# A change to a kernel

A Trainium2 kernel in raw Bass. Each change is traced through the code before it is run; then its result is given, and at the end why.

## The inputs

The reference program's inputs, by name, type and shape:

~~~text
L0_attn_hidden_states: float32 [1, 1024, 512]
L0_attn_Wq: float32 [4096, 512]
L0_attn_bq: float32 [4096]
L0_attn_Wk: float32 [1024, 512]
L0_attn_bk: float32 [1024]
L0_attn_Wv: float32 [1024, 512]
L0_attn_bv: float32 [1024]
L0_attn_Wo: float32 [512, 4096]
L0_attn_M: float32 [8, 128, 128]
L0_attn_z: float32 [8, 128]
L0_ffn_ln_w: float32 [512]
L0_ffn_gate_w: float32 [1792, 512]
L0_ffn_up_w: float32 [1792, 512]
L0_ffn_down_w: float32 [512, 1792]
L1_attn_Wqkv: float32 [512, 544]
L1_attn_Wo: float32 [512, 512]
L1_ffn_base_W: float32 [512, 512]
L1_ffn_gate_W: float32 [28, 512]
L1_ffn_lora_A: float32 [28, 8, 512]
L1_ffn_lora_B: float32 [28, 512, 8]
~~~

## The kernel

This version passes the check below. Parts that the changes do not touch are left out, as marked.

~~~python
from contextlib import ExitStack
import numpy as np
import concourse.bass as bass
from concourse import mybir
F32 = mybir.dt.float32
F32R = mybir.dt.float32r
BF16 = mybir.dt.bfloat16
U32 = mybir.dt.uint32
ALU = mybir.AluOpType
ACT = mybir.ActivationFunctionType
X = mybir.AxisListType.X
P = 128
S = 1024
HID = 512
NT = S // P
KC = HID // P
BANK = 512
LN_EPS = 1e-5
H0, D0, G0 = 8, 128, 4
DEN_EPS = 1e-6
INNER = 1792
NJ = INNER // P
RMS_EPS = 1e-5
HALF = 4
WCH = 2 * KC * P + HID
GW, UW, DW = 0, KC * P, 2 * KC * P
RAW_BUFS = 3
WBUFS = 3
WO_BUFS = 6
HEADS_AT = (0, 2, 5, 8)
FOLD_BANKS = (4, 5, 7, 4, 5, 7, 5, 7)
H1, D1 = 32, 16
PAIRS = H1 // 2
SCALE = float(D1) ** -0.5
BIAS_ROWS = 6
PD = 2 * D1
LOW, HIGH2, BIAS_AT = 32, 64, 96
STK = BIAS_AT + D1
SPAN = S // 2
CHUNKS = HID // P
CHUNK_ROWS = PAIRS * SPAN * D1 // P
QKV = HID + P
VW = 32
S1_BUFS, S2_BUFS, P_BUFS = 3, 3, 12
LEAD, DELAY = 3, 3
EARLY_THIRD = 12
NE, RANK, SCALING = 28, 8, 2.0
ER = NE * RANK
LG = NE + ER
PHASES = 4
def split12(v):
    v = np.asarray(v, np.float32)
    hi = ((v.view(np.uint32) + np.uint32(0x800)) & np.uint32(0xFFFFF000)).view(np.float32)
    return hi, (v - hi).astype(np.float32)
def constants():
    slopes = ((2.0 ** (-(2.0 ** -2.0))) ** np.arange(1, H1 + 1, dtype=np.float64)).astype(np.float32)
    s_hi, s_lo = split12(slopes)
    pos = np.arange(S, dtype=np.float32)
    a_hi, a_lo = split12(-(s_hi[None, :] * pos[:, None]))
    w0 = -(s_lo[None, :] * pos[:, None])
    b_hi, b_lo = split12(w0)
    one = np.ones((S, 1), np.float32)
    q_bias = np.stack([one * s_hi, a_hi, a_lo, one * s_lo, b_hi, b_lo], -1)
    q_rows = np.zeros((D1, 2, PAIRS, SPAN), np.float32)
    q_rows[:2 * BIAS_ROWS] = q_bias.reshape(2, SPAN, PAIRS, 2 * BIAS_ROWS).transpose(3, 0, 2, 1)
    k_bias = np.stack([pos, one[:, 0], one[:, 0], pos, one[:, 0], one[:, 0]], -1)
    k_rows = np.zeros((D1, 2, S), np.float32)
    for p in range(2):
        k_rows[BIAS_ROWS * p:BIAS_ROWS * (p + 1), p, :] = k_bias.T
    rows = np.concatenate([q_rows[:, h].reshape(P, -1) for h in range(2)], axis=1)
    k_pick = np.zeros((P, 2), np.float32)
    for p, starts in enumerate(((0, LOW, HIGH2), (D1, LOW + D1, HIGH2 + D1))):
        for start in starts:
            k_pick[start:start + D1, p] = 1
    w0 = w0.reshape(NT, P, PAIRS, 2).transpose(1, 0, 3, 2)
    c = np.arange(P)
    later = np.where(c[None, :] > c[:, None], np.float32(-1e30), np.float32(0))
    masks = np.stack([np.eye(P, dtype=np.float32), later, later.T])
    return {
        "c_ident": np.eye(P, dtype=np.float32),
        "c_masks": masks.transpose(1, 0, 2),
        "c_rows": rows,
        "c_krows": k_rows.reshape(2 * D1, 2, SPAN),
        "c_kpick": k_pick,
        "c_w0": w0,
        "c_iota": np.tile(np.arange(NE, dtype=np.float32), (P, 1)),
    }
def score_pieces(t):
    kw = (t + 1) * P
    out = []
    if kw <= BANK:
        n = BANK // kw
        for j in range(0, PAIRS, n):
            out += [(p, j, n, 0, kw, 0) for p in range(2)]
    else:
        rest = kw - BANK
        n = BANK // rest
        for j in range(0, PAIRS, n):
            out += [(p, j + i, 1, 0, BANK, 0) for i in range(n) for p in range(2)]
            out += [(p, j, n, BANK, rest, 1) for p in range(2)]
    return out
def early_maxima_order():
    first = [(0, n) for n in range(len(score_pieces(0)) + 1)]
    second = [(1, n) for n in range(len(score_pieces(1)))]
    third = [(2, n) for n in range(len(score_pieces(2)))]
    turn = (1, len(second))
    return [first[0:2] + second[0:1],
            second[1:4], first[2:4] + second[4:5], second[5:8], first[4:6] + second[8:9],
            second[9:12], first[6:8] + second[12:13], second[13:15], first[8:] + second[15:],
            third[0:3], third[3:6], [turn] + third[6:8], third[8:EARLY_THIRD]]
def row_maxima_order():
    order = sum(early_maxima_order(), [])
    order += [(2, n) for n in range(EARLY_THIRD, len(score_pieces(2)))]
    for t in range(3, NT):
        items = [(t, n) for n in range(len(score_pieces(t)))]
        order += items[:DELAY] + [(t - 1, len(score_pieces(t - 1)))] + items[DELAY:]
    order.append((NT - 1, len(score_pieces(NT - 1))))
    return order
def attention_slots():
    slots = [[t, kb, p, None, None, None] for t in range(NT) for p in range(2) for kb in range(t + 1)]
    scores = len(slots)
    for e in range(2 * (NT + 2)):
        slots.append([None, None, None, None, None, e])
    for slot in slots:
        slot[3] = [[] for g in range(4)]
        slot[4] = [[] for g in range(5)]
    start = [t * (t + 1) for t in range(NT)]
    left = row_maxima_order()[len(sum(early_maxima_order(), [])):]
    due = [left.index((t, len(score_pieces(t)))) + 1 if t >= 2 else 0 for t in range(NT)]
    done, credit = 0, 0.0
    for n in range(4 * (start[NT - 1] - LEAD)):
# ... lines 132 to 155 left out
    for t in range(NT):
        for q in range(2):
            slots[start[t] + (q + 1) * (t + 1)][4][3].append((t, f"copy{q}"))
        if t < NT - 1:
            steps = (("turn0", 0, 4), ("norm0", 1, 2), ("turn1", 1, 4), ("norm1", 2, 2), ("turn2", 2, 4),
                     ("high", 3, 1), ("low", 3, 3), ("project0", 4, 0), ("project1", 4, 1), ("project2", 4, 2),
                     ("project3", 4, 3), ("stats", 5, 1), ("apply", 6, 0))
            steps3 = (("stats3", -1, 1), ("norm3", 0, 0), ("turn3", 0, 4), ("high3", 1, 1), ("low3", 1, 3))
        else:
            steps = (("turn0", halfway[t] - enter[t], 4), ("norm0", halfway[t] - enter[t], 4),
                     ("turn1", 0, 4), ("norm1", 0, 4), ("turn2", 2, 0),
                     ("high", 2, 0), ("low", 2, 0), ("project0", 3, 0), ("project1", 3, 0), ("project2", 3, 0),
                     ("project3", 3, 0), ("stats", 3, 0), ("apply", 3, 4))
            steps3 = (("stats3", -2, 4), ("norm3", -1, 4), ("turn3", 0, 4), ("high3", 0, 4), ("low3", 0, 4))
        for step, after, place in steps:
            slots[enter[t] + after][4][place].append((t, step))
        for step, after, place in steps3:
# ... lines 173 to 175 left out
    projected_before = [sum(e < at for e in enter) for at in turn3]
    normed_before = [2 * p + (projected_before[NT - 2] == NT - 1 and p == NT - 1 and halfway[NT - 1] < at)
                     for p, at in zip(projected_before, turn3)]
    return slots, turned3_before, projected_before, normed_before
def build(nc, A, out):
    ctx = ExitStack()
    with ctx:
        def sb(name, shape, dt=F32):
            return ctx.enter_context(nc.sbuf_tensor(name, shape, dt))
        def sem(name):
            return ctx.enter_context(nc.semaphore(name))
        def sems(name, n):
            return [sem(f"{name}{i}") for i in range(n)]
        x = sb("x", [P, NT, HID])
        nx = sb("nx", [P, 2, 2, HID])
# ... lines 191 to 221 left out
        sb("arena", [P, room // 4])
        def at(name, start, kb, shape, dt=F32):
            size = int(np.prod(shape[1:])) * mybir.dt.size(dt)
            assert start + int(kb * kib) + size <= b_at + room, (name, start + kb * kib + size - b_at - room)
            return nc.alloc_sbuf_tensor_at(name, shape, dt, offset=start + int(kb * kib))
        mt_hi = at("mt_hi", b_at, 0, [P, KC, S], F32R)
        mt_lo = at("mt_lo", b_at, 16, [P, KC, S], F32R)
# ... lines 229 to 262 left out
        kv = at("kv", c_at, 64, [P, SPAN])
        qh = at("qh", c_at, 82, [P, CHUNKS, SPAN], F32R)
        ql = at("ql", c_at, 118, [P, CHUNKS, SPAN], F32R)
        rows = at("rows", c_at, 110, [P, 2 * CHUNK_ROWS], F32R)
        k_rows = nt_hi[0:2 * D1].rearrange("r h k n -> r h (k n)")
        wo1_raw = at("wo1_raw", c_at, 66, [P, KC, HID])
        wo1_hi = at("wo1_hi", c_at, 82, [P, KC, HID], F32R)
        wo1_lo = at("wo1_lo", c_at, 90, [P, KC, HID], F32R)
        probs = at("probs", c_at, 98, [P, P_BUFS, BANK])
        o_sb = at("o_sb", c_at, 122, [P, 2, BANK])
        we_raw = at("we_raw", c_at, 64, [P, 2, HID + LG])
# ... lines 274 to 277 left out
        attn = nx[:, 1, 0, :]
        at_hi, at_lo = nt_hi[:, 0], nt_lo[:, 0]
        delta3 = at("delta3", c_at, 110, [P, 2, HID])
        psum = ctx.enter_context(nc.psum_tensor("psum", [P, 8, BANK], F32))
        TR = [psum[:, b, :] for b in (6, 7, 6, 4)]
        Q0, SIGT, Y0 = psum[:, 0:2, :], psum[:, 2:4, :], [psum[:, 4, :], psum[:, 5, :]]
        FOLD = [psum[:, b, :] for b in FOLD_BANKS]
        GATE, UP, Y1 = psum[:, 0, :], psum[:, 1, :], psum[:, 2:6, :]
        QP, KVP, VT = [psum[:, 0, :], psum[:, 1, :]], [psum[:, 7, :], psum[:, 4, :]], psum[:, 5, :]
        S1 = [psum[:, b, :] for b in (2, 3, 7)]
        S2 = [psum[:, b, :] for b in (0, 1, 6)]
        S2_LAST = [psum[:, b, :] for b in (6, 0, 1, 2, 3)]
        PV, BG = psum[:, 5, :], psum[:, 4, :]
        O3, L3 = [psum[:, b, :] for b in (0, 1, 5, 6)], [psum[:, 2, 0:LG], psum[:, 3, 0:LG]]
        HT = psum[:, 7, 0:2 * P]
        x_in = sems("x_in", NT)
        id_in, bq_in, row_in, m_in, tab_in = map(sem, ("id_in", "bq_in", "row_in", "m_in", "tab_in"))
        row_spread, row_ready = map(sem, ("row_spread", "row_ready"))
        wq_in = sems("wq_in", 2 * KC)
        wo0_in = sems("wo0_in", WO_BUFS)
        wkv_in, wo1_in, lb_in = sem("wkv_in"), sem("wo1_in"), sem("lb_in")
        wf_in, we_in = wq_in[0:RAW_BUFS], wq_in[RAW_BUFS:RAW_BUFS + 2]
        pre_var, pre_rstd, nx_ready, tr_done, nt_hi_ready, nt_ready = (
            sems(n, PHASES) for n in ("pre_var", "pre_rstd", "nx_ready", "tr_done", "nt_hi_ready", "nt_ready"))
        nx_unscaled = sem("nx_unscaled")
        y_done, post_var, post_rstd, delta_ready, x_ready = (
            sems(n, PHASES) for n in ("y_done", "post_var", "post_rstd", "delta_ready", "x_ready"))
        dve_step, pool_step = sem("dve_step"), sem("pool_step")
        mask_ready = sem("mask_ready")
        wq_hi_ready, wq_ready = map(sem, ("wq_hi_ready", "wq_ready"))
        wo_paired, mw_done, mw_hi_ready, mw_ready = map(sem, ("wo_paired", "mw_done", "mw_hi_ready", "mw_ready"))
        q0_done, q0_ready, q0_exp, q0_relu, sig_ready, prod_ready, den_ready, sig_scaled = map(
            sem, ("q0_done", "q0_ready", "q0_exp", "q0_relu", "sig_ready", "prod_ready", "den_ready", "sig_scaled"))
        sigt_done, sigt_hi_ready, sigt_ready = map(sem, ("sigt_done", "sigt_hi_ready", "sigt_ready"))
        wf_hi_ready, wf_ready, g_done, u_done, silu_ready, hid_f_ready, hid_hi_ready, hid_ready, down_done = map(
            sem, ("wf_hi_ready", "wf_ready", "g_done", "u_done", "silu_ready", "hid_f_ready", "hid_hi_ready",
                  "hid_ready", "down_done"))
        wkv_hi_ready, wkv_ready, wo1_hi_ready, wo1_ready = map(
            sem, ("wkv_hi_ready", "wkv_ready", "wo1_hi_ready", "wo1_ready"))
        kv_done, kv_copied, k_hi_ready, k_ready, v_turned, v_ready, pads_ready = map(
            sem, ("kv_done", "kv_copied", "k_hi_ready", "k_ready", "v_turned", "v_ready", "pads_ready"))
        q_done, q_hi_ready, q_low_ready, rows_ready, qrow_in, kt_in = map(
            sem, ("q_done", "q_hi_ready", "q_low_ready", "rows_ready", "qrow_in", "kt_in"))
        q_in = sems("q_in", CHUNKS)
        s1_done, s1_read, shift_ready, shift_t_ready = map(sem, ("s1_done", "s1_read", "shift_ready", "shift_t_ready"))
        shift_in = sems("shift_in", 2)
        s2_done, p_ready, pv_done, o_read = map(sem, ("s2_done", "p_ready", "pv_done", "o_read"))
        bg_o, bg_o_read, bg_a, at_hi_ready, bg_a_read = map(sem, ("bg_o", "bg_o_read", "bg_a", "at_hi_ready", "bg_a_read"))
        we_hi_ready, we_ready, lb_hi_ready, lb_ready = map(sem, ("we_hi_ready", "we_ready", "lb_hi_ready", "lb_ready"))
        l3_done, gap_ready, gap_exp, hs_ready, ht_done, ht_hi_ready, ht_ready = map(
            sem, ("l3_done", "gap_ready", "gap_exp", "hs_ready", "ht_done", "ht_hi_ready", "ht_ready"))
        out_sem = sem("out_sem")
        slots, turned3_before, projected_before, normed_before = attention_slots()
        pieces = [score_pieces(t) for t in range(NT)]
        s1_order = row_maxima_order()
        s1_use = {item: use for use, item in enumerate(s1_order)}
        batch_base = [t * (t + 1) for t in range(NT)]
        early = early_maxima_order()
        last_use = 4 * batch_base[NT - 1]
        def masked_on_dve(t, n):
            q, j, nh, k0, kw, part = pieces[t][n]
            return nh == 1 and k0 + kw == (t + 1) * P
        def s1_bank(use):
            return S1[use % S1_BUFS]
        def s2_bank(use):
            return S2[use % S2_BUFS] if use < last_use else S2_LAST[(use - last_use) % len(S2_LAST)]
        def wo0(h):
            b = h % WO_BUFS
            return wo0_raw[:, b] if b < 4 else wo0_more[b - 4][:]
        def wq_piece(w, i):
            return w[:, i % KC, i // KC * HID:(i // KC + 1) * HID]
        def cols(t):
            return slice(t * P, (t + 1) * P)
        def span(h):
            return slice(h * SPAN, (h + 1) * SPAN)
        def pairs(n):
            return slice(4 * (n % CHUNKS), 4 * (n % CHUNKS) + 4)
        def q_high_of(n):
            return qh[:, n] if n < CHUNKS else mt_hi[:, n % CHUNKS, span(0)]
        def q_low_of(n):
            return ql[:, n] if n < CHUNKS else mt_lo[:, n % CHUNKS, span(0)]
        def tile_transpose(p, t):
            if p in (1, 2):
                return mt_hi[:, :, cols(t)], mt_lo[:, :, cols(t)]
            if p == 3:
                return qt[:, 0:KC, cols(t)], qt[:, KC:2 * KC, cols(t)]
            return nt_hi[:, t % 2], nt_lo[:, t % 2]
        def delta_of(p, t):
            if p == 1 and t % HALF >= 2:
                return nx[:, 1, t % 2, :]
            return (delta3 if p == 3 else delta)[:, t % 2, :]
        def f32(ap):
            return ap.bitcast(F32)
        block = ctx.enter_context(nc.Block())
        @block.sync
        def _(sp):
            def tile_in(t):
                sp.dma_start(x[:, t, :], A["x"][0, cols(t), :]).then_inc(x_in[t], 16)
            def wq_piece_in(i):
                sp.dma_start(wq_piece(wq_raw, i), wq_piece(A["wq"], i)).then_inc(wq_in[i], 16)
            def output_in(h):
                if h >= WO_BUFS:
                    sp.wait_ge(mw_done, h - WO_BUFS + 1)
                sp.dma_start(wo0(h), A["wo0"][h].rearrange("p (g n) -> p g n", g=G0)).then_inc(wo0_in[h % WO_BUFS], 16)
# ... lines 382 to 424 left out
            def bias_rows_in(h):
                if h:
                    sp.wait_ge(qrow_in, 16 * h)
                sp.dma_start(f32(qt[BIAS_AT:BIAS_AT + D1, :, span(h)]),
                             f32(rows[:, h * CHUNK_ROWS:(h + 1) * CHUNK_ROWS])).then_inc(qrow_in, 16)
            def key_rows_in(h):
                sp.wait_ge(k_hi_ready, h + 1)
                if h:
                    sp.wait_ge(kt_in, 16 * h)
                sp.dma_start(f32(kt[BIAS_AT:BIAS_AT + D1, :, span(h)]), f32(k_rows[:, h, :])).then_inc(kt_in, 16)
            def queries_in(n):
                f, rest = n % CHUNKS, (pairs(n), span(n // CHUNKS))
                if n >= CHUNKS:
                    sp.wait_ge(q_in[f], 48)
                sp.wait_ge(q_hi_ready, n + 1)
                sp.dma_start(f32(qt[(slice(0, PD), *rest)]), f32(q_high_of(n))).then_inc(q_in[f], 16)
                sp.dma_start(f32(qt[(slice(HIGH2, HIGH2 + PD), *rest)]), f32(q_high_of(n))).then_inc(q_in[f], 16)
                sp.wait_ge(q_low_ready, n + 1)
                sp.dma_start(f32(qt[(slice(LOW, LOW + PD), *rest)]), f32(q_low_of(n))).then_inc(q_in[f], 16)
            def shift_rows_in(t):
                sp.wait_ge(shift_t_ready, t + 1)
                for p in range(2):
                    for part in range(2):
                        row = BIAS_AT + BIAS_ROWS * p + BIAS_ROWS - 2 + part
                        src = (2 * p + part) * PAIRS
                        sp.dma_start(f32(qt[row:row + 1, :, cols(t)]), f32(shift_t[src:src + PAIRS, t % 2, :]))\
                          .then_inc(shift_in[t % 2], 16)
            bias_rows_in(0)
            key_rows_in(0)
            for n in range(CHUNKS):
                queries_in(n)
            bias_rows_in(1)
# ... lines 457 to 481 left out
        def _(dve):
            steps = [0]
            def link(ins):
                steps[0] += 1
                ins.then_inc(dve_step, 1)
                dve.wait_ge(dve_step, steps[0])
            def stats(kind, i, src, ready):
                link(dve.bn_stats(bn[:, kind, i % NT, :], src))
                link(dve.bn_aggr(mv[:, kind, i, :], bn[:, kind, i % NT, :]))
                v = mv[:, kind, i, 1:2]
                if kind == 0 and i // NT == 1:
                    ins = dve.tensor_scalar(ve[:, kind, i:i + 1], v, 1.0 + RMS_EPS, LN_EPS * RMS_EPS, ALU.mult, ALU.add)
                else:
                    ins = dve.tensor_scalar(ve[:, kind, i:i + 1], v, LN_EPS, None, ALU.add)
                ins.then_inc(ready, 1)
            def pre_stats(p, t):
                if p == 0:
                    dve.wait_ge(x_in[t], 16)
                else:
                    dve.wait_ge(x_ready[p - 1], t + 1)
                stats(0, p * NT + t, x[:, t, :], pre_var[p])
            def pre_norm(p, t):
                i = p * NT + t
                dve.wait_ge(pre_rstd[p], t + 1)
                if t >= 2:
                    dve.wait_ge(tr_done[p], t - 1)
                dve.tensor_scalar(nx[:, int(p == 1), t % 2, :], x[:, t, :], mv[:, 0, i, 0:1], rstd[:, 0, i:i + 1],
                                  ALU.subtract, ALU.mult).then_inc(nx_unscaled if p == 1 else nx_ready[p], 1)
            def pre_lo(p, t):
                hi, lo = tile_transpose(p, t)
                dve.wait_ge(nt_hi_ready[p], t + 1)
                dve.tensor_tensor(lo, TR[p].rearrange("p (k n) -> p k n", k=KC), f32(hi), ALU.subtract)\
                   .then_inc(nt_ready[p], 1)
            def post_stats(p, t, y):
                dve.wait_ge(y_done[p], t + 1)
                stats(1, p * NT + t, y, post_var[p])
            def wq_low(i):
                dve.wait_ge(wq_hi_ready, i + 1)
                dve.tensor_tensor(wq_piece(wq_lo, i), wq_piece(wq_raw, i), f32(wq_piece(wq_hi, i)), ALU.subtract)\
                   .then_inc(wq_ready, 1)
            def mw_low(h):
                dve.wait_ge(mw_hi_ready, h + 1)
                dve.tensor_tensor(mw_lo[:, h, :], FOLD[h], f32(mw_hi[:, h, :]), ALU.subtract).then_inc(mw_ready, 1)
            def q_bias(t):
                dve.wait_ge(q0_done, t + 1)
                if t == 0:
                    dve.wait_ge(row_ready, 1)
                if t:
                    dve.wait_ge(q0_exp, t)
                    dve.wait_ge(q0_relu, t)
                dve.tensor_tensor(q0[:], Q0.rearrange("p a n -> p (a n)"), bq_b[:], ALU.add).then_inc(q0_ready, 1)
            def sigma(t):
                dve.wait_ge(q0_exp, t + 1)
                dve.wait_ge(q0_relu, t + 1)
                if t >= 2:
                    dve.wait_ge(sigt_done, t - 1)
                dve.scalar_tensor_tensor(sig[:, t % 2, :], e0[:], 1.0, q0[:], ALU.min, ALU.add).then_inc(sig_ready, 1)
            def denominator(t):
                dve.wait_ge(prod_ready, t + 1)
                link(dve.tensor_reduce(den[:, t, 0, :], prod[:].rearrange("p (h d) -> p h d", h=H0), X, ALU.add))
                link(dve.tensor_scalar(den[:, t, 1, :], den[:, t, 0, :], DEN_EPS, None, ALU.add))
                dve.reciprocal(den[:, t, 2, :], den[:, t, 1, :]).then_inc(den_ready, 1)
            def sig_low(t):
                dve.wait_ge(sigt_hi_ready, t + 1)
                dve.tensor_tensor(sigt_lo[:], SIGT.rearrange("p a (h n) -> p (a h) n", h=H0 // 2), f32(sigt_hi[:]),
                                  ALU.subtract).then_inc(sigt_ready, 1)
            def hidden(c):
                dve.wait_ge(silu_ready, c + 1)
                dve.wait_ge(u_done, c + 1)
                if c >= 2:
                    dve.wait_ge(hid_ready, c - 1)
                dve.tensor_tensor(hid[:, c % 2, :], silu[:, c % 2, :], UP, ALU.mult).then_inc(hid_f_ready, 1)
            def hidden_low(c):
                dve.wait_ge(hid_hi_ready, c + 1)
                dve.tensor_tensor(hid_lo[:, c % 2, :], hid[:, c % 2, :], f32(hid_hi[:, c % 2, :]), ALU.subtract)\
                   .then_inc(hid_ready, 1)
# ... lines 558 to 596 left out
            def y1(t):
                return Y1[:, t % HALF, :]
# ... lines 599 to 620 left out
            def q_low(n):
                dve.wait_ge(q_hi_ready, n + 1)
                dve.scalar_tensor_tensor(q_low_of(n), QP[n % 2], SCALE, f32(q_high_of(n)), ALU.mult, ALU.subtract)\
                   .then_inc(q_low_ready, 1)
            def k_low(h):
                dve.wait_ge(k_hi_ready, h + 1)
                r = slice(HIGH2, HIGH2 + PD)
                for p in range(2):
                    ins = dve.scalar_tensor_tensor(kt[r, p, span(h)], KVP[h][r, :], kpick[r, p:p + 1],
                                                   f32(kt[r, p, span(h)]), ALU.mult, ALU.subtract)
                ins.then_inc(k_ready, 1)
            def row_maxima(t, n):
                b = t % 2
                use = s1_use[t, n]
                if n < len(pieces[t]):
                    q, j, nh, k0, kw, part = pieces[t][n]
                    dve.wait_ge(s1_done, use + 1)
                    if n == 0 and t >= 2:
                        dve.wait_ge(shift_ready, t - 1)
# ... lines 640 to 647 left out
                    if n < len(pieces[t]) - 1:
                        return
                    dve.wait_ge(s1_read, use + 1)
                    m = rowmax[:, b, 0, :]
                    if (t + 1) * P > BANK:
# ... lines 653 to 659 left out
                else:
                    dve.wait_ge(s1_done, use + 1)
                    if t >= 2:
                        dve.wait_ge(shift_in[b], 64 * (t // 2))
                    dve.tensor_copy(shift_t[:, b, :], s1_bank(use)[0:4 * PAIRS, 0:P]).then_inc(s1_read, 1)
                    dve.wait_ge(s1_read, use + 1)
                    dve.sem_inc(shift_t_ready, 1)
            def early_maxima(place):
                for item in early[place]:
                    row_maxima(*item)
# ... lines 670 to 720 left out
            def gates(t):
                dve.wait_ge(l3_done, t + 1)
                l = logit[:, t % 2, :]
                link(dve.tensor_copy(l, L3[t % 2][:, 0:NE]))
                link(dve.max(top[:, t, :], l))
                dve.tensor_tensor(prob[:, t, 0:1], top[:, t, 1:2], top[:, t, 0:1], ALU.subtract).then_inc(gap_ready, 1)
                link(dve.max_index(topi[:, t, :], top[:, t, :], l))
                link(dve.tensor_copy(top[:, t, 0:2], topi[:, t, 0:2]))
# ... lines 729 to 744 left out
            def h_low(t):
                dve.wait_ge(ht_hi_ready, t + 1)
                dve.tensor_tensor(ht_lo[:, t % 2], HT[0:ER // 2, :].rearrange("p (c n) -> p c n", c=2),
                                  f32(ht_hi[:, t % 2]), ALU.subtract).then_inc(ht_ready, 1)
# ... lines 749 to 776 left out
        def _(act):
            def split_hi(dst, src, sem_, scale=1.0):
                act.activation(dst, src, ACT.Copy, scale=scale).then_inc(sem_, 1)
            def pre_hi(p, t):
                hi, _ = tile_transpose(p, t)
                act.wait_ge(tr_done[p], t + 1)
                if p == 0 and t >= 2:
                    act.wait_ge(q0_done, t - 1)
                split_hi(hi, TR[p].rearrange("p (k n) -> p k n", k=KC), nt_hi_ready[p])
            def post_apply(p, t, y):
                i = p * NT + t
                act.wait_ge(post_rstd[p], t + 1)
                if p == 1:
                    if t >= HALF:
                        act.wait_ge(x_ready[p], t - HALF + 1)
                elif t >= 2:
                    act.wait_ge(x_ready[p], t - 1)
                act.activation(delta_of(p, t), y, ACT.Identity, bias=mv[:, 1, i, 0:1],
                               scale=rstd[:, 1, i:i + 1]).then_inc(delta_ready[p], 1)
            def wq_high(i):
                act.wait_ge(wq_in[i], 16)
                split_hi(wq_piece(wq_hi, i), wq_piece(wq_raw, i), wq_hi_ready)
            def row_out(dst, src, n):
                act.wait_ge(row_spread, n)
                act.activation(dst, src, ACT.Copy).then_inc(row_ready, 1)
# ... lines 802 to 807 left out
            def sig_high(t):
                act.wait_ge(sigt_done, t + 1)
                if t:
                    act.wait_ge(y_done[0], t)
                split_hi(sigt_hi[:], SIGT.rearrange("p a (h n) -> p (a h) n", h=H0 // 2), sigt_hi_ready)
            def weight_hi(c):
                act.wait_ge(wf_in[c % RAW_BUFS], 16 + 16 * (c // RAW_BUFS + 1))
                if c >= WBUFS:
                    act.wait_ge(down_done, c - WBUFS + 1)
                elif c == 0:
                    act.wait_ge(q0_done, NT)
                split_hi(wf_hi[:, c % WBUFS, :], wf_raw[:, c % RAW_BUFS, :], wf_hi_ready)
            def gate_silu(c):
                act.wait_ge(g_done, c + 1)
                if c >= 2:
                    act.wait_ge(hid_f_ready, c - 1)
                act.activation(silu[:, c % 2, :], GATE, ACT.Silu).then_inc(silu_ready, 1)
# ... lines 825 to 833 left out
                def mw_high(h):
                    act.wait_ge(mw_done, h + 1)
                    split_hi(mw_hi[:, h, :], FOLD[h], mw_hi_ready)
# ... lines 837 to 883 left out
            def q_high(n):
                act.wait_ge(q_done, n + 1)
                split_hi(q_high_of(n), QP[n % 2], q_hi_ready, SCALE)
            def keys_values(h):
                act.wait_ge(kv_done, h + 1)
                if h:
                    act.wait_ge(v_turned, h)
                act.activation(kv[:], KVP[h], ACT.Copy).then_inc(kv_copied, 1)
                for p in range(2):
                    r = slice(0, STK)
                    ins = act.activation(kt[r, p, span(h)], KVP[h][r, :], ACT.Copy, scale=kpick[r, p:p + 1])
                ins.then_inc(k_hi_ready, 1)
            def values_in(h):
                act.wait_ge(v_turned, h + 1)
                act.activation(vals[:, HALF * h:HALF * (h + 1), 0:D1],
                               VT.rearrange("p (t n) -> p t n", t=HALF)[:, :, BIAS_AT:BIAS_AT + D1], ACT.Copy)\
                   .then_inc(v_ready, 1)
# ... lines 901 to 936 left out
            def experts(e):
# ... lines 938 to 948 left out
                elif 2 <= i:
                    post_apply(3, i - 2, O3[(i - 2) % 4])
            batch = 0
            for t, kb, p, after, steps_back, e in slots:
                for g in range(4):
                    for u, step in steps_back[g]:
                        back(u, step)
                    if t is not None:
                        use = 4 * batch + g
                        act.wait_ge(s2_done, use + 1)
                        if batch >= P_BUFS // 4 and g == 0:
                            act.wait_ge(pv_done, batch - P_BUFS // 4 + 1)
                        act.activation(probs[:, use % P_BUFS, :], s2_bank(use), ACT.Exp).then_inc(p_ready, 1)
                batch += t is not None
                for u, step in steps_back[4]:
                    back(u, step)
                if e is not None:
                    experts(e)
        @block.gpsimd
        def _(pool):
            steps = [0]
            def link(ins):
                steps[0] += 1
                ins.then_inc(pool_step, 1)
                pool.wait_ge(pool_step, steps[0])
            def power(dst, src):
                return pool.tensor_tensor(dst, src, mhalf[:], ALU.pow)
            def pre_scale(p, t):
                i = p * NT + t
                pool.wait_ge(pre_var[p], t + 1)
                power(rstd[:, 0, i:i + 1], ve[:, 0, i:i + 1]).then_inc(pre_rstd[p], 1)
            def weigh(t):
                if t == 0:
                    pool.wait_ge(row_ready, 3)
                pool.wait_ge(nx_unscaled, t + 1)
                n = nx[:, 1, t % 2, :]
                pool.tensor_tensor(n, n, lnw[:], ALU.mult).then_inc(nx_ready[1], 1)
            def post_scale(p, t):
                i = p * NT + t
                pool.wait_ge(post_var[p], t + 1)
                link(power(rstd[:, 1, i:i + 1], ve[:, 1, i:i + 1]))
                m = mv[:, 1, i, 0:1]
                pool.tensor_scalar(m, m, rstd[:, 1, i:i + 1], -1.0, ALU.mult, ALU.mult).then_inc(post_rstd[p], 1)
            def add(p, t):
                pool.wait_ge(delta_ready[p], t + 1)
                pool.tensor_tensor(x[:, t, :], x[:, t, :], delta_of(p, t), ALU.add).then_inc(x_ready[p], 1)
# ... lines 995 to 999 left out
            def weight_lo(c):
                pool.wait_ge(wf_hi_ready, c + 1)
                b, r = c % WBUFS, c % RAW_BUFS
                pool.tensor_tensor(wf_lo[:, b, :], wf_raw[:, r, :], f32(wf_hi[:, b, :]), ALU.subtract)\
                    .then_inc(wf_ready, 1)
            def pair_wo(h):
                pool.wait_ge(wo0_in[h % WO_BUFS], 16 * (h // WO_BUFS + 1))
                w = wo0(h)
                pool.tensor_tensor(w[:, 0:2], w[:, 0:2], w[:, 2:4], ALU.add).then_inc(wo_paired, 1)
            for i in range(NT + 2):
                if 3 <= i:
                    pre_scale(1, i - 3)
                if i + 2 < NT:
                    pre_scale(0, i + 2)
                for h in (range(0, 3), range(3, 6), range(6, 8))[i] if i < 3 else ():
                    pair_wo(h)
                if i == 3:
# ... lines 1017 to 1022 left out
                if i < NT:
                    pool.wait_ge(sig_ready, i + 1)
                    if i:
                        pool.wait_ge(den_ready, i)
                    else:
                        pool.wait_ge(row_ready, 3)
                    pool.tensor_tensor(prod[:], sig[:, i % 2, :], z_b[:], ALU.mult).then_inc(prod_ready, 1)
# ... lines 1030 to 1061 left out
            post_scale(1, 7)
            add(1, 5)
            pre_scale(2, 4)
            add(1, 6)
            pre_scale(2, 5)
            add(1, 7)
            pre_scale(2, 6)
            pre_scale(2, 7)
            pool.wait_ge(wo1_in, 16)
            pool.wait_ge(q_done, 2 * CHUNKS)
            for f in range(CHUNKS):
                pool.wait_ge(q_in[f], 48)
            for k in range(KC):
                pool.tensor_copy(wo1_hi[:, k], wo1_raw[:, k]).then_inc(wo1_hi_ready, 1)
                pool.wait_ge(wo1_hi_ready, k + 1)
                pool.tensor_tensor(wo1_lo[:, k], wo1_raw[:, k], f32(wo1_hi[:, k]), ALU.subtract).then_inc(wo1_ready, 1)
            def expert_weights(k):
                pool.wait_ge(we_in[k % 2], 16 + 16 * (k // 2 + 1))
                pool.tensor_copy(we_hi[:, k, :], we_raw[:, k % 2, :]).then_inc(we_hi_ready, 1)
                pool.wait_ge(we_hi_ready, k + 1)
                pool.tensor_tensor(we_lo[:, k, :], we_raw[:, k % 2, :], f32(we_hi[:, k, :]), ALU.subtract)\
                    .then_inc(we_ready, 1)
            def adapter_weights(c):
                pool.wait_ge(lb_in, 16 * (c + 1))
                pool.tensor_copy(lb_hi[:, c, :], lb_raw[:]).then_inc(lb_hi_ready, 1)
                pool.wait_ge(lb_hi_ready, c + 1)
                pool.tensor_tensor(lb_lo[:, c, :], lb_raw[:], f32(lb_hi[:, c, :]), ALU.subtract).then_inc(lb_ready, 1)
            for t, kb, p, after, steps_back, e in slots:
                for g in range(5):
                    for u, step in steps_back[g]:
                        if step == "stats":
                            post_scale(2, u)
                        elif step == "apply":
                            add(2, u)
                            if u == 1:
                                for f in range(CHUNKS):
                                    pool.wait_ge(q_in[f], 96)
                            if u in (1, 2, 4, 5):
                                expert_weights((1, 2, 4, 5).index(u))
                            if u == 5:
                                adapter_weights(0)
                        elif step == "stats3":
                            pre_scale(3, u)
                            if u == 6:
                                adapter_weights(1)
                if e is not None and e % 2:
                    i = e // 2
                    if 2 <= i <= NT:
                        add(3, i - 2)
                    if 1 <= i <= NT:
                        post_scale(3, i - 1)
        @block.tensor
        def _(pe):
            def product(dst, hi, lo, w_hi, w_lo, first, last):
                pe.matmul(dst, hi, w_hi, start=first, stop=False, skip_group_check=True)
                pe.matmul(dst, hi, w_lo, start=False, stop=False, skip_group_check=True)
                return pe.matmul(dst, lo, w_hi, start=False, stop=last, skip_group_check=True)
            def turn(dst, src):
                return pe.transpose(dst, src, ident[:])
            def pre_turn(p, t):
                pe.wait_ge(nx_ready[p], t + 1)
                if t:
                    pe.wait_ge(nt_ready[p], t)
                if p == 0 and t == 2:
                    pe.wait_ge(row_ready, 3)
                for k in range(KC):
                    ins = turn(TR[p][:, k * P:(k + 1) * P], nx[:, int(p == 1), t % 2, k * P:(k + 1) * P])
                ins.then_inc(tr_done[p], 1)
            def gate_up(c, part):
                b = c % WBUFS
                tok = slice(c // NJ * HALF * P, (c // NJ + 1) * HALF * P)
                pe.wait_ge(wf_ready, c + 1)
                if c % NJ == 0:
                    pe.wait_ge(nt_ready[1], HALF * (c // NJ + 1))
                dst, start, free, done = ((GATE, GW, silu_ready, g_done), (UP, UW, hid_f_ready, u_done))[part]
                if c:
                    pe.wait_ge(free, c)
                else:
                    pe.wait_ge(q0_ready, NT)
                for k in range(KC):
# ... lines 1142 to 1146 left out
            def spread(dst, start, n):
                for i in range(n):
                    w = slice(P + start + i * HID, P + start + (i + 1) * HID)
                    ins = pe.matmul(dst[:, i * HID:(i + 1) * HID], vec[:, 0:P], vec[:, w], start=True, stop=True)
                ins.then_inc(row_spread, 1)
# ... lines 1152 to 1213 left out
            def down(c):
# ... lines 1215 to 1224 left out
                if j < NJ - 1:
                    ins.then_inc(down_done, 1)
                else:
                    pe.wait_ge(y_done[1], HALF * (c // NJ + 1))
                    pe.sem_inc(down_done, 1)
# ... lines 1230 to 1242 left out
            def s1_item(t, n):
                use = s1_use[t, n]
                dst = s1_bank(use)
                if use >= S1_BUFS:
                    pe.wait_ge(s1_read, use - S1_BUFS + 1)
                if (t, n) == (HALF, 0):
                    pe.wait_ge(qrow_in, 32)
                    pe.wait_ge(kt_in, 32)
                    pe.wait_ge(k_ready, 2)
                    for f in range(CHUNKS):
                        pe.wait_ge(q_in[f], 96)
                if n == len(pieces[t]):
                    pe.wait_ge(shift_ready, t + 1)
# ... lines 1256 to 1258 left out
                q, j, nh, k0, kw, part = pieces[t][n]
                diagonal = k0 + kw == (t + 1) * P and not masked_on_dve(t, n)
                for i in range(nh):
                    ins = pe.matmul(dst[:, i * kw:(i + 1) * kw], qt[0:STK, j + i, cols(t)], kt[:, q, k0:k0 + kw],
                                    start=(i == 0), stop=not diagonal, skip_group_check=True)
                if diagonal:
                    ins = pe.matmul(dst[:, 0:nh * kw].rearrange("p (h k) -> p h k", h=nh)[:, :, kw - P:kw],
                                    masks[:, 0, :], masks[:, 1, :].unsqueeze(1).broadcast_to([P, nh, P]),
                                    start=False, stop=True, skip_group_check=True)
                ins.then_inc(s1_done, 1)
            def project(h, k, dst, w):
                pe.matmul(dst, wkv_hi[:, k, w], mt_hi[:, k, span(h)], start=(k == 0), stop=False)
                pe.matmul(dst, wkv_hi[:, k, w], mt_lo[:, k, span(h)], start=False, stop=False)
                return pe.matmul(dst, wkv_lo[:, k, w], mt_hi[:, k, span(h)], start=False, stop=(k == KC - 1))
            def queries(n, ks):
                if ks[0] == 0 and n >= 2:
                    pe.wait_ge(q_low_ready, n - 1)
                f = n % CHUNKS
                for k in ks:
                    ins = project(n // CHUNKS, k, QP[n % 2], slice(f * P, (f + 1) * P))
                if ks[-1] == KC - 1:
                    ins.then_inc(q_done, 1)
            def keys(h):
                for k in range(KC):
                    ins = project(h, k, KVP[h], slice(HID, QKV))
                ins.then_inc(kv_done, 1)
            def turn_values(h):
                pe.wait_ge(kv_copied, h + 1)
                if h:
                    pe.wait_ge(v_ready, h)
                for t in range(HALF):
                    ins = turn(VT[:, t * P:(t + 1) * P], kv[:, t * P:(t + 1) * P])
                ins.then_inc(v_turned, 1)
            def early_items(place):
                for t, n in early[place]:
                    if n < len(pieces[t]):
                        q, j, nh, k0, kw, part = pieces[t][n]
                        pe.wait_ge(q_in[(j + nh - 1) // 4], 48)
                    s1_item(t, n)
            first_half, second_half, whole = range(KC // 2), range(KC // 2, KC), range(KC)
# ... lines 1299 to 1309 left out
            queries(2, second_half)
            pre_turn(2, 6)
            queries(3, first_half)
            pre_turn(2, 7)
            queries(3, second_half)
            pe.wait_ge(nt_ready[2], NT)
            keys(1)
            queries(4, whole)
            turn_values(1)
            pe.wait_ge(mask_ready, 1)
            pe.wait_ge(kt_in, 16)
            pe.wait_ge(qrow_in, 16)
            pe.wait_ge(k_ready, 1)
            early_items(0)
            for f in range(1, CHUNKS):
                for k in whole:
                    queries(CHUNKS + f, [k])
                    early_items(KC * (f - 1) + k + 1)
            def s2_piece(use, t, kb, p, g):
                dst = s2_bank(use)
                if use < last_use + S2_BUFS:
                    if use >= S2_BUFS:
                        pe.wait_ge(p_ready, use - S2_BUFS + 1)
                elif use < last_use + len(S2_LAST):
                    pe.wait_ge(s1_read, len(s1_order))
                else:
                    pe.wait_ge(p_ready, use - len(S2_LAST) + 1)
                diagonal = kb == t
                ins = pe.matmul(dst, kt[:, p, cols(kb)], qt[0:STK, 4 * g:4 * g + 4, cols(t)],
                                start=True, stop=not diagonal, skip_group_check=True)
                if diagonal:
                    ins = pe.matmul(dst, masks[:, 0, :], masks[:, 2, :].unsqueeze(1).broadcast_to([P, 4, P]),
                                    start=False, stop=True, skip_group_check=True)
                ins.then_inc(s2_done, 1)
            def values(batch, t, kb, p):
                pe.wait_ge(p_ready, 4 * batch + 4)
                if kb == 0 and t + p:
                    pe.wait_ge(o_read, 2 * t + p)
                for g in range(4):
                    ins = pe.matmul(PV[VW * g:VW * (g + 1), :], vals[:, kb, :],
                                    probs[:, (4 * batch + g) % P_BUFS, :], start=(kb == 0), stop=(kb == t),
                                    skip_group_check=True)
                ins.then_inc(pv_done, 1)
            def back(t, step):
                if step in ("turn0", "turn1"):
                    q = int(step == "turn1")
                    pe.wait_ge(o_read, 2 * t + q + 1)
                    if q == 0 and t:
                        pe.wait_ge(delta_ready[2], t)
                    if q == 0 and t == 0:
                        pe.wait_ge(k_ready, 2)
                    if turned3_before[q][t]:
                        pe.wait_ge(nt_ready[3], turned3_before[q][t])
                    if q == 1:
                        pe.wait_ge(bg_o_read, 2 * t + 1)
                    for i in range(4):
                        ins = turn(BG[:, i * P:(i + 1) * P], o_sb[:, q, i * P:(i + 1) * P])
                    ins.then_inc(bg_o, 1)
                elif step == "turn2":
                    pe.wait_ge(bg_o_read, 2 * t + 2)
                    for k in range(KC):
                        ins = turn(BG[:, k * P:(k + 1) * P], attn[:, k * P:(k + 1) * P])
                    ins.then_inc(bg_a, 1)
# ... lines 1373 to 1420 left out
            pe.wait_ge(v_ready, 2)
            pe.wait_ge(q_low_ready, 2 * CHUNKS)
            batch = 0
            before = None
            for t, kb, p, after, steps_back, e in slots:
                if kb == 0 and p == 0:
                    pe.wait_ge(shift_in[t % 2], 64 * (t // 2 + 1))
                for g in range(4):
                    if g == 3 and before is not None:
                        values(*before)
                    for u, step in steps_back[g]:
                        back(u, step)
                    if t is not None:
                        s2_piece(4 * batch + g, t, kb, p, g)
                    for item in after[g]:
                        s1_item(*item)
                before = (batch, t, kb, p) if t is not None else None
                batch += t is not None
                for u, step in steps_back[4]:
                    back(u, step)
                if e is not None:
                    experts(e)
def layouts(i):
    def hidden_major(w):
        return w.T.reshape(KC, P, w.shape[0]).transpose(1, 0, 2)
# ... lines 1446 to 1449 left out
    wqkv = i["L1_attn_Wqkv"].reshape(KC, P, HID + 2 * D1)
    q_cols = wqkv[:, :, :HID].reshape(KC, P, CHUNKS, 4, PD).transpose(0, 1, 2, 4, 3).reshape(KC, P, HID)
    k_cols, v_cols = wqkv[:, :, HID:HID + D1], wqkv[:, :, HID + D1:]
    experts = np.concatenate([i["L1_ffn_base_W"], i["L1_ffn_gate_W"], i["L1_ffn_lora_A"].reshape(ER, HID)])
# ... lines 1454 to 1468 left out
def kernel(**inputs):
# ... lines 1470 to 1473 left out
    for name, a in {**layouts({n: np.asarray(v) for n, v in inputs.items()}), **constants()}.items():
        a = np.ascontiguousarray(a)
        arrays[f"in_{name}"] = a
        aps[name] = nc.dram_tensor(f"in_{name}", a.shape, mybir.dt.from_np(a.dtype), kind="ExternalInput").ap()
    out = nc.dram_tensor("out_0", (1, S, HID), F32, kind="ExternalOutput").ap()
# ... lines 1479 to 1482 left out
~~~

## The check

Each version is built for the chip and then run in the instruction-level simulator with its race detector on. The run must end, and the outputs must be finite and agree with the reference within bounds. A version can fail by a data race, a semaphore race, a deadlock, NaN or inf, wrong values, a read of memory that it has not written, or a refusal by the build. The simulator fills memory that was never written with NaN and refuses most reads of bytes that still belong to an earlier tile.

## Change 1, to the kernel above

~~~diff
--- before.py
+++ after.py
@@ -85,6 +85,8 @@
         "c_w0": w0,
         "c_iota": np.tile(np.arange(NE, dtype=np.float32), (P, 1)),
     }
+def masked_on_pool(t, p):
+    return 0 < t < NT - 1 or (t, p) == (NT - 1, 0)
 def score_pieces(t):
     kw = (t + 1) * P
     out = []
@@ -302,6 +304,7 @@
         nx_unscaled = sem("nx_unscaled")
         y_done, post_var, post_rstd, delta_ready, x_ready = (
             sems(n, PHASES) for n in ("y_done", "post_var", "post_rstd", "delta_ready", "x_ready"))
+        p_masked = sem("p_masked")
         dve_step, pool_step = sem("dve_step"), sem("pool_step")
         mask_ready = sem("mask_ready")
         wq_hi_ready, wq_ready = map(sem, ("wq_hi_ready", "wq_ready"))
@@ -1086,24 +1089,35 @@
                 pool.tensor_copy(lb_hi[:, c, :], lb_raw[:]).then_inc(lb_hi_ready, 1)
                 pool.wait_ge(lb_hi_ready, c + 1)
                 pool.tensor_tensor(lb_lo[:, c, :], lb_raw[:], f32(lb_hi[:, c, :]), ALU.subtract).then_inc(lb_ready, 1)
+            zero = pool.to_reg(0.0)
+            batch = 0
             for t, kb, p, after, steps_back, e in slots:
                 for g in range(5):
+                    if t is not None and g < 4 and kb == t and masked_on_pool(t, p):
+                        use = 4 * batch + g
+                        piece = probs[:, use % P_BUFS, :].rearrange("p (h q) -> p h q", h=4)
+                        pool.wait_ge(p_ready, use + 1)
+                        pool.affine_select(piece, piece, [[0, 4], [1, P]], ALU.is_ge, zero, base=0,
+                                           channel_multiplier=-1).then_inc(p_masked, 1)
                     for u, step in steps_back[g]:
                         if step == "stats":
                             post_scale(2, u)
                         elif step == "apply":
                             add(2, u)
-                            if u == 1:
-                                for f in range(CHUNKS):
-                                    pool.wait_ge(q_in[f], 96)
-                            if u in (1, 2, 4, 5):
-                                expert_weights((1, 2, 4, 5).index(u))
-                            if u == 5:
-                                adapter_weights(0)
                         elif step == "stats3":
                             pre_scale(3, u)
                             if u == 6:
                                 adapter_weights(1)
+                for u, step in steps_back[0]:
+                    if step == "apply":
+                        if u == 1:
+                            for f in range(CHUNKS):
+                                pool.wait_ge(q_in[f], 96)
+                        if u in (1, 2, 4, 5):
+                            expert_weights((1, 2, 4, 5).index(u))
+                        if u == 5:
+                            adapter_weights(0)
+                batch += t is not None
                 if e is not None and e % 2:
                     i = e // 2
                     if 2 <= i <= NT:
@@ -1334,7 +1348,7 @@
                     pe.wait_ge(s1_read, len(s1_order))
                 else:
                     pe.wait_ge(p_ready, use - len(S2_LAST) + 1)
-                diagonal = kb == t
+                diagonal = kb == t and not masked_on_pool(t, p)
                 ins = pe.matmul(dst, kt[:, p, cols(kb)], qt[0:STK, 4 * g:4 * g + 4, cols(t)],
                                 start=True, stop=not diagonal, skip_group_check=True)
                 if diagonal:
@@ -1342,7 +1356,10 @@
                                     start=False, stop=True, skip_group_check=True)
                 ins.then_inc(s2_done, 1)
             def values(batch, t, kb, p):
-                pe.wait_ge(p_ready, 4 * batch + 4)
+                if kb == t and masked_on_pool(t, p):
+                    pe.wait_ge(p_masked, 4 * (2 * t + p - 1))
+                else:
+                    pe.wait_ge(p_ready, 4 * batch + 4)
                 if kb == 0 and t + p:
                     pe.wait_ge(o_read, 2 * t + p)
                 for g in range(4):
~~~

### Trace

1. The diff, in order.
- New `masked_on_pool(t, p)`: true for t = 1..6 with both p, and for (7, 0).
- New semaphore `p_masked`.
- Pool loop: `zero` register, a `batch` counter, and `affine_select` in place on a piece of `probs` for diagonal slots, incrementing `p_masked`.
- Pool loop: the `q_in` waits, `expert_weights` and `adapter_weights(0)` move from inside the g loop to after it, and are keyed on `steps_back[0]`.
- PE `s2_piece`: no mask matmul where Pool masks. This touches the S2 banks and the `stop` flag.
- PE `values`: waits on `p_masked` instead of `p_ready` for those batches.

2. Is the count in `values` right? Slots run t, then p, then kb, so each (t, p) ends with one diagonal batch. Batches 0 and 1 (t = 0) are unmasked. Batch 3 is (1, kb 1, p 0): the wait is 4*(2+0-1) = 4, and Pool has made four increments. Batch 5 is (1, 1, p 1): 8. A middle trip, (4, p 1), gives 4*8 = 32: t = 1..3 give six batches, and t = 4 gives two, so 8*4 = 32. The last, (7, p 0), gives 4*13 = 52: twelve batches for t = 1..6 plus one. (7, p 1) falls to `p_ready`. The counts agree.

3. Does Pool pick the same piece as ACT? Both use `use = 4 * batch + g` and `use % P_BUFS`, and both add `t is not None` to `batch` once per slot. At batch 3, g 0: use 12, slot 0, wait `p_ready >= 13`. ACT alone increments `p_ready`, once per use, so 13 means use 12 has completed. Identical indices close this.

4. Can ACT overwrite a piece that Pool is still masking? ACT waits `pv_done, batch - P_BUFS // 4 + 1`. At batch 6 that is `pv_done >= 4`, meaning values of batch 3 are complete, and these waited for `p_masked >= 4`. Use 24 reuses slot 0 only after that. PE reads the piece after the same wait. Write, mask, read and rewrite are chained by completion increments.

5. Is the mask direction right? The matmul has `kt[:, p, cols(kb)]` stationary, so the partition is the key c and the free axis is (4 heads, 128 queries q). The removed mask is `later.T`, which is -1e30 where the row exceeds the column, i.e. c > q. The select computes 0*h + q - c and keeps it where >= 0. Element c = q is kept; c = 1, q = 0 becomes 0. The same triangle is removed. Before, exp(-1e30 + s) was 0, so the values match.

6. Is the operand legal? `probs` is SBUF fp32, [128, 4, 128], with partitions in dim 0. The Trainium skill's PSUM page bars GpSimd from PSUM, and nothing here lies in PSUM. Each Q7 core serves its own 16 partitions and reads only what it writes, plus ACT's data behind a semaphore. Consecutive selects touch different slots. The register holds 0.0 throughout.

7. Does dropping the second matmul leave PSUM right? `start=True` overwrites the 512-column bank, `stop=True` ends the group, and `s2_done` rides on the same matmul. (0, *) and (7, 1) still mask. Bank reuse still waits on `p_ready`, after ACT has read. Pool never reads the bank, so this is sufficient.

8. What do unmasked future keys give before the select? Head 0 has slope 2^-0.25 = 0.841. The exponent carries slope*(k - q) plus a score difference, shifted by a maximum taken over permitted keys only. At k - q = 127 the bias is 106.8, and fp32 exp overflows near 88.7. So an infinity can sit in `probs` between ACT and Pool, in masked corners only. Does it reach the sum? A multiplication by 0 would give NaN, but the instruction is a select with fill `zero`. PE reads only after `p_masked`. For all kept elements the exponent is near or below 0. The infinity stays transient. The check asks for finite outputs; whether the simulator also rejects an intermediate infinity is not shown. This stays an open risk.

9. Can the new Pool waits form a cycle? Pool in slot n does mask g, then steps g. ACT does steps g, then exp g. With `apply` at place 0: ACT's `post_apply` needs `post_rstd`, which `stats` gave one slot earlier at place 1, and `x_ready` of u - 2, given earlier still. ACT then does exp 0, Pool masks, and Pool adds. With `stats` at place 1, Pool needs exp 1 first; ACT's consumer is in the next slot. For t = 7, `stats` is at place 0 and `apply` at place 4: Pool masks at most piece 0 before the statistic, and exp 0 does not wait on it. PE's values of batch n run at g = 3 of slot n + 1, while the masks of batch n need only the four pieces of slot n. No printed cycle appears.

10. Can the moved weight work block masks? `expert_weights` waits for `q_in` at 96 and `we_in`. `q_in` needs `q_low_ready` 8, which PE awaits before the slots. The `we_in` load sits on SP behind left-out lines, possibly among the shift rows, so its order cannot be settled. The old code also ran it ahead of later `post_scale` and `add`, on which the back steps depend, but masks are needed sooner, so some hang risk remains.

11. Does the move lose or reorder a call? For t < 7 the table has ("apply", 6, 0), so `steps_back[0]` finds u = 1, 2, 4, 5. u = 7 at place 4 needs none. Could `adapter_weights(1)`, at `stats3` of 6, now precede `adapter_weights(0)` in one slot? `stats3` of 6 needs `x_ready[2]` of tile 6, whose `apply` belongs to a later entry than that of tile 5. The placement code is partly left out, but this dependency keeps the order.

12. Semaphores: the declared list sums to about 155 with `p_masked`, against the 256 on the core, of which some are reserved. No buffer is added.

13. Weighing. Counts, slots, triangle and reuse agree. The riskiest new access is Pool's in-place write of `probs` between ACT and PE; `pe.wait_ge(p_masked, 4 * (2 * t + p - 1))` and ACT's `pv_done` wait close it. The main doubt is the transient overflow of step 8, then the unseen SP order of step 10. The select removes the infinity before any consumer, so finite, matching outputs are forecast, with moderate confidence.

Verdict before the run: it passes the check (chance of passing: 60 in 100).

### Result

The version produced NaN or inf.

~~~text
NonfiniteError: dt.float32@psum_set:[[4096, 128], [1, 512]]_acted has 254 nonfinite elements, 0.3875732421875%
~~~

## Trying a fix

Step 8 found this: `_acted` is the exp of a 128 by 512 PSUM score piece, and 254 of 65536 fits head 0, whose 22 farthest diagonals alone hold 253 entries. Piece g = 0 must be masked before `ACT.Exp`, head 1 (bias 89.8) included; later heads need none.

~~~diff
--- before.py
+++ after.py
@@ -1094,5 +1094,5 @@
             for t, kb, p, after, steps_back, e in slots:
                 for g in range(5):
-                    if t is not None and g < 4 and kb == t and masked_on_pool(t, p):
+                    if t is not None and 0 < g < 4 and kb == t and masked_on_pool(t, p):
                         use = 4 * batch + g
                         piece = probs[:, use % P_BUFS, :].rearrange("p (h q) -> p h q", h=4)
@@ -1349,5 +1349,5 @@
                 else:
                     pe.wait_ge(p_ready, use - len(S2_LAST) + 1)
-                diagonal = kb == t and not masked_on_pool(t, p)
+                diagonal = kb == t and not (g and masked_on_pool(t, p))
                 ins = pe.matmul(dst, kt[:, p, cols(kb)], qt[0:STK, 4 * g:4 * g + 4, cols(t)],
                                 start=True, stop=not diagonal, skip_group_check=True)
@@ -1358,5 +1358,5 @@
             def values(batch, t, kb, p):
                 if kb == t and masked_on_pool(t, p):
-                    pe.wait_ge(p_masked, 4 * (2 * t + p - 1))
+                    pe.wait_ge(p_masked, 3 * (2 * t + p - 1))
                 else:
                     pe.wait_ge(p_ready, 4 * batch + 4)
~~~

Piece 0 holds heads 0 to 7 and gets its mask on PE again. From head 8 on the slope is at most 0.21, a bias of 26.7, far from 88.7. Pool now makes three increments a batch, hence the factor 3; its wait for piece 3 also covers ACT's write of piece 0. The order of the `we_in` loads on SP remains unseen, and a hang there may have been hidden. A pass is likelier. Chance of passing: 83 in 100.

The patched version passed the check.

The pass confirms that masking piece 0 on PE removes the infinity, and that the moved weight work ends; the patched version was not run on a chip. It cures the fault: the large exponents are masked before exp. It gives up Pool's masking of piece 0, a quarter of it. "Later heads need none" was not tested for heads 2 to 7, which PE masks with heads 0 and 1; head 2 has a bias of 75.5, so it would also need a score difference of about 13 to overflow. "Piece 0 holds heads 0 to 7" is true only of both parities together: each piece has four heads.

## Why change 1 failed

The deciding rule is the check's own: "NaN or inf" fails a version, and the message shows that this includes a value on the way, before Pool's select. Before the change the mask matmul added -1e30 ahead of `ACT.Exp`, so exp never saw a large positive argument from a forbidden key. On a chip the select would likely discard the infinities before PE reads.

The trace in hindsight. Step 8 found the overflow but left it open: "whether the simulator also rejects an intermediate infinity is not shown". The check lists "NaN or inf" as a way to fail and does not limit it to values that a consumer reads, so an infinity on the way had to be counted as a likely failure. The step computed head 0 alone. Head 1, at 0.707*127 = 89.8, passes the limit by only about 1.1, so its overflow depends on the scores; head 0 passes it by about 18, so its overflow was near certain.

Step 13 named the overflow as the main doubt, then set it aside because the select removes the infinity before any consumer.

Step 5 compared only values after the select; the old mask also bounded the argument of exp.

The hang risk of step 10 did not appear: the patched version keeps the moved weight work, and its check ended. The counts of step 2 hold for four masks a batch; the patched version makes three.

To carry over. When a causal mask moves from before an exp to after it, compute the largest argument of exp that the mask no longer bounds, here per head (slope times the largest key-minus-query distance in the block, plus the score less the maximum subtracted, against the 88.7 limit), and treat an overflow on the way as a failure of this check even if a later select would erase it.
